# Reciprocal square roots for the group norm and the two token norms: activation function, refinement steps and semaphore chain reworked

A Trainium2 kernel in raw Bass, reviewed for correctness before it was run.

## The reference

~~~python
import numpy as np
import jax
import jax.numpy as jnp
def _softmax(x, axis=-1):
    return jax.nn.softmax(x, axis=axis)
def _gelu(x):
    return jax.nn.gelu(x, approximate=True)
def _silu(x):
    return jax.nn.silu(x)
def _sigmoid(x):
    return jax.nn.sigmoid(x)
def _layernorm(x, axis=-1, eps=1e-05):
    m = jnp.mean(x, axis=axis, keepdims=True)
    v = jnp.var(x, axis=axis, keepdims=True)
    return (x - m) / jnp.sqrt(v + eps)
def _scatter_add(tgt, idx, src, axis=0):
    return tgt.at[idx].add(src)
def _segment_sum(src, seg, n):
    return jax.ops.segment_sum(src, seg, n)
kernel_name = 'mk_conv_attn_hybrid_d2_conv_nchw128_r2_6cfd5d'
def setup_inputs(seed: int=0):
    np.random.seed(seed)
    _w = jnp.asarray
    def _rec_inputs():
        import jax
        import jax.numpy as jnp
        _gk = jax.random.key(seed)
        x = -0.000929 + 1 * jax.random.normal(jax.random.fold_in(_gk, 1), (2, 64, 32, 32), jnp.float32)
        return x
    x = _rec_inputs()
    def _L0_conv_setup():
        import jax, jax.numpy as jnp
        import numpy as np
        B, C, H, W = (2, 64, 32, 32)
        NUM_HEADS = 8
        GN_GROUPS = 8
        GN_EPS = 1e-05
        key = jax.random.key(seed)
        ks = jax.random.split(key, 11)
        s = 0.02
        return {'x': jax.random.normal(ks[0], (B, C, H, W), dtype=jnp.float32), 'Wq': jax.random.normal(ks[1], (C, C), dtype=jnp.float32) * s, 'bq': jnp.zeros((C,), dtype=jnp.float32), 'Wk': jax.random.normal(ks[2], (C, C), dtype=jnp.float32) * s, 'bk': jnp.zeros((C,), dtype=jnp.float32), 'Wv': jax.random.normal(ks[3], (C, C), dtype=jnp.float32) * s, 'bv': jnp.zeros((C,), dtype=jnp.float32), 'Wo': jax.random.normal(ks[4], (C, C), dtype=jnp.float32) * s, 'bo': jnp.zeros((C,), dtype=jnp.float32), 'gn_w': jnp.ones((C,), dtype=jnp.float32), 'gn_b': jnp.zeros((C,), dtype=jnp.float32)}
    _L0_conv_all = _L0_conv_setup()
    _L0_conv_in = {k: v for k, v in _L0_conv_all.items() if k in ('Wq', 'bq', 'Wk', 'bk', 'Wv', 'bv', 'Wo', 'bo', 'gn_w', 'gn_b')}
    del _L0_conv_all
    def _L1_attn_setup():
        import jax, jax.numpy as jnp
        import numpy as np
        B, N, D = (8, 1024, 64)
        N_LAYER, N_HEAD = (4, 8)
        PARAMS_STD = 0.05
        def _attention(V, Q, Z):
            n = Z.shape[1]
            Attn = jnp.einsum('bni,ij,bmj->bnm', Z, Q, Z)
            values = jnp.einsum('ij,bnj->bni', V, Z)
            return jnp.einsum('bnm,bmi->bni', Attn, values) / n
        key = jax.random.key(seed)
        kz, kv, kq = jax.random.split(key, 3)
        Z = jax.random.normal(kz, (B, N, D), dtype=jnp.float32)
        v_matrix = PARAMS_STD * jax.random.normal(kv, (N_LAYER, N_HEAD, 1, D, D), dtype=jnp.float32)
        q_matrix = PARAMS_STD * jax.random.normal(kq, (N_LAYER, N_HEAD, 1, D, D), dtype=jnp.float32)
        return {'Z': Z, 'v_matrix': v_matrix, 'q_matrix': q_matrix}
    _L1_attn_all = _L1_attn_setup()
    _L1_attn_in = {k: v for k, v in _L1_attn_all.items() if k in ('v_matrix', 'q_matrix')}
    del _L1_attn_all
    def _L1_ffn_setup():
        import jax, jax.numpy as jnp
        import numpy as np
        B, N, D, C, E, K = (8, 4096, 64, 64, 8, 2)
        key = jax.random.key(seed)
        k0, k1, k2 = jax.random.split(key, 3)
        x = jax.random.normal(k0, (B, N, D), dtype=jnp.float32)
        router_w = jax.random.normal(k1, (D, E), dtype=jnp.float32) * 0.05
        router_b = jnp.zeros((E,), dtype=jnp.float32)
        expert_w = jax.random.normal(k2, (E, D, C), dtype=jnp.float32) * (1.0 / np.sqrt(D))
        expert_b = jnp.zeros((E, C), dtype=jnp.float32)
        return {'x': x, 'router_w': router_w, 'router_b': router_b, 'expert_w': expert_w, 'expert_b': expert_b}
    _L1_ffn_all = _L1_ffn_setup()
    _L1_ffn_in = {k: v for k, v in _L1_ffn_all.items() if k in ('router_w', 'router_b', 'expert_w', 'expert_b')}
    del _L1_ffn_all
    return {'x': x, 'L0_conv_Wq': _L0_conv_in['Wq'], 'L0_conv_bq': _L0_conv_in['bq'], 'L0_conv_Wk': _L0_conv_in['Wk'], 'L0_conv_bk': _L0_conv_in['bk'], 'L0_conv_Wv': _L0_conv_in['Wv'], 'L0_conv_bv': _L0_conv_in['bv'], 'L0_conv_Wo': _L0_conv_in['Wo'], 'L0_conv_bo': _L0_conv_in['bo'], 'L0_conv_gn_w': _L0_conv_in['gn_w'], 'L0_conv_gn_b': _L0_conv_in['gn_b'], 'L1_attn_v_matrix': _L1_attn_in['v_matrix'], 'L1_attn_q_matrix': _L1_attn_in['q_matrix'], 'L1_ffn_router_w': _L1_ffn_in['router_w'], 'L1_ffn_router_b': _L1_ffn_in['router_b'], 'L1_ffn_expert_w': _L1_ffn_in['expert_w'], 'L1_ffn_expert_b': _L1_ffn_in['expert_b']}
def reference(x, L0_conv_Wq, L0_conv_bq, L0_conv_Wk, L0_conv_bk, L0_conv_Wv, L0_conv_bv, L0_conv_Wo, L0_conv_bo, L0_conv_gn_w, L0_conv_gn_b, L1_attn_v_matrix, L1_attn_q_matrix, L1_ffn_router_w, L1_ffn_router_b, L1_ffn_expert_w, L1_ffn_expert_b):
    import jax
    import jax.numpy as jnp
    def _L0_conv_ref(x, Wq, bq, Wk, bk, Wv, bv, Wo, bo, gn_w, gn_b):
        import jax, jax.numpy as jnp
        import numpy as np
        B, C, H, W = (2, 64, 32, 32)
        NUM_HEADS = 8
        GN_GROUPS = 8
        GN_EPS = 1e-05
        b, c, h, w = x.shape
        nh = NUM_HEADS
        dh = c // nh
        scale = dh ** (-0.5)
        x_seq = x.reshape(b, c, h * w).transpose(0, 2, 1)
        def proj(W, bias):
            y = jnp.einsum('bnc,dc->bnd', x_seq, W) + bias
            return y.reshape(b, -1, nh, dh).transpose(0, 2, 1, 3)
        q = proj(Wq, bq)
        k = proj(Wk, bk)
        v = proj(Wv, bv)
        attn = jnp.einsum('bhnd,bhmd->bhnm', q, k) * scale
        attn = jax.nn.softmax(attn, axis=-1)
        out = jnp.einsum('bhnm,bhmd->bhnd', attn, v)
        out = out.transpose(0, 2, 1, 3).reshape(b, -1, c)
        out = jnp.einsum('bnc,dc->bnd', out, Wo) + bo
        out = out.transpose(0, 2, 1).reshape(b, c, h, w)
        g = GN_GROUPS
        og = out.reshape(b, g, c // g, h, w)
        mean = jnp.mean(og, axis=(2, 3, 4), keepdims=True)
        var = jnp.var(og, axis=(2, 3, 4), keepdims=True)
        og = (og - mean) * jax.lax.rsqrt(var + GN_EPS)
        normed = og.reshape(b, c, h, w) * gn_w[None, :, None, None] + gn_b[None, :, None, None]
        return normed + x
    def _L1_attn_ref(Z, v_matrix, q_matrix):
        import jax, jax.numpy as jnp
        import numpy as np
        B, N, D = (8, 1024, 64)
        N_LAYER, N_HEAD = (4, 8)
        PARAMS_STD = 0.05
        def _attention(V, Q, Z):
            n = Z.shape[1]
            Attn = jnp.einsum('bni,ij,bmj->bnm', Z, Q, Z)
            values = jnp.einsum('ij,bnj->bni', V, Z)
            return jnp.einsum('bnm,bmi->bni', Attn, values) / n
        n_layer, n_head = (v_matrix.shape[0], v_matrix.shape[1])
        for i in range(n_layer):
            Zi = Z
            residues = jnp.zeros_like(Zi)
            for j in range(n_head):
                Vij = v_matrix[i, j, 0]
                Qij = q_matrix[i, j, 0]
                residues = residues + _attention(Vij, Qij, Zi)
            Z = Zi + residues / n_head
        return Z
    def _L1_ffn_ref(x, router_w, router_b, expert_w, expert_b):
        import jax, jax.numpy as jnp
        import numpy as np
        B, N, D, C, E, K = (8, 4096, 64, 64, 8, 2)
        router_probs = jax.nn.softmax(x @ router_w + router_b, axis=-1)
        top_p, top_i = jax.lax.top_k(router_probs, K)
        top_p = top_p / jnp.sum(top_p, axis=-1, keepdims=True)
        expert_out = jnp.einsum('bnd,edc->bnec', x, expert_w) + expert_b
        gathered = jnp.take_along_axis(expert_out, top_i[..., None], axis=2)
        return jnp.einsum('bnk,bnkc->bnc', top_p, gathered)
    def _gn(v, G=32, eps=1e-05):
        B_, C_, H_, W_ = v.shape
        g = v.reshape(B_, G, C_ // G, H_, W_)
        m = jnp.mean(g, axis=(2, 3, 4), keepdims=True)
        s = jnp.var(g, axis=(2, 3, 4), keepdims=True)
        return ((g - m) / jnp.sqrt(s + eps)).reshape(v.shape)
    def _ln_c(v, eps=1e-06):
        m = jnp.mean(v, axis=1, keepdims=True)
        s = jnp.var(v, axis=1, keepdims=True)
        return (v - m) / jnp.sqrt(s + eps)
    def _ln_t(v, eps=1e-05):
        m = jnp.mean(v, axis=-1, keepdims=True)
        s = jnp.var(v, axis=-1, keepdims=True)
        return (v - m) / jnp.sqrt(s + eps)
    def _to_tokens(v):
        B_, C_, H_, W_ = v.shape
        return v.reshape(B_, C_, H_ * W_).transpose(0, 2, 1)
    def _from_tokens(t, like):
        B_, C_, H_, W_ = like.shape
        return t.transpose(0, 2, 1).reshape(B_, C_, H_, W_)
    x = _L0_conv_ref(x, L0_conv_Wq, L0_conv_bq, L0_conv_Wk, L0_conv_bk, L0_conv_Wv, L0_conv_bv, L0_conv_Wo, L0_conv_bo, L0_conv_gn_w, L0_conv_gn_b)
    t = _to_tokens(x)
    t = t + _L1_attn_ref(_ln_t(t), L1_attn_v_matrix, L1_attn_q_matrix)
    t = t + _L1_ffn_ref(_ln_t(t), L1_ffn_router_w, L1_ffn_router_b, L1_ffn_expert_w, L1_ffn_expert_b)
    x = _from_tokens(t, x)
    return x
_drawn_inputs = setup_inputs
def setup_inputs(seed=0):
    import zlib
    import numpy as np
    out = dict(_drawn_inputs(seed))
    spreads = {'L0_conv_bq': (0.0, 0.8),
     'L0_conv_bk': (0.0, 0.8),
     'L0_conv_bv': (0.0, 0.1),
     'L0_conv_bo': (0.0, 0.1),
     'L0_conv_gn_w': (1.0, 0.2),
     'L0_conv_gn_b': (0.0, 0.1),
     'L1_ffn_router_b': (0.0, 0.1),
     'L1_ffn_expert_b': (0.0, 0.317)}
    factors = {'L0_conv_Wq': 6.742, 'L0_conv_Wk': 8.0, 'L0_conv_Wv': 4.363}
    for name, (base, spread) in spreads.items():
        noise = np.random.default_rng([zlib.crc32(name.encode()), seed]).standard_normal(out[name].shape)
        drawn = base * np.exp(spread * noise) if base else spread * noise
        out[name] = jnp.asarray(drawn.astype(out[name].dtype))
    for name, factor in factors.items():
        out[name] = (out[name] * factor).astype(out[name].dtype)
    return out
~~~

## The kernel before

This version passed the check below.

Parts that the change does not touch are left out, as marked.

~~~python
from contextlib import ExitStack
from concourse import mybir
ALU = mybir.AluOpType
ACT = mybir.ActivationFunctionType
AX_X = mybir.AxisListType.X
AX_XY = mybir.AxisListType.XY
AX_XYZ = mybir.AxisListType.XYZ
F32 = mybir.dt.float32
F32R = mybir.dt.float32r
BF16 = mybir.dt.bfloat16
U32 = mybir.dt.uint32
P = 128
B = 2
C = 64
N = 1024
H = 8
DH = C // H
NH = 512
HALVES = N // NH
TT = N // P
QB = 256
QT = QB // P
PP = H // 2
BLOCKS = [(b, pp, qh) for b in range(B) for pp in range(PP) for qh in range(HALVES)]
UNITS = TT * len(BLOCKS)
HT = NH // P
VW = 32
LAYERS = 4
NHEAD = 8
E = 8
SCALE = float(DH) ** -0.5
EPS = 1e-5
PARTS = 3
HG = 4
MAX_ROW = 96
SPLIT = 2
OPERAND_LOADS = 10
COMBOS = SPLIT * SPLIT
HEAD_AT = 64
TOP_ROW = COMBOS * DH
HALF_ROWS = 64
SCORE_ROWS = TOP_ROW + SPLIT
CHUNKS = (("q", 0), ("k", 0), ("k", 1), ("q", 1))
BY_POOL_CHUNK = 3
WARM_COLS = 256
SMALL_BANK = 3
FIRST_IDLE = 30
TOGETHER = 2
RUNS = UNITS // TOGETHER
RUNS_OF = TT // TOGETHER
PAIRS_OF = 2 * TOGETHER
PHASE = 3
VALUES_LAG = 4
MAX_BANKS = 4
ROWS_AHEAD = 3
LEAD = TT + 2
CATCH_UP = (0, 1)
V_TILES = {2: (0, 1), 5: (1, 3), 6: (3, 5), 7: (5, 7), 8: (7, 8)}
FILL = 8
DIRECT = 2
NORM_LAG = 3
NORM_GROUPS = ((0, 5), (5, 10), (10, 13))
TOKEN_RING = 10
NORM_AFTER = 5
LAST = len(BLOCKS) - 1
LATE = LAST - 2
ATTN_T_BANKS = (6, 0, 4)
ST_BANKS = (4, 5, 6)
WIDE_BANKS = (0, 4, 2)
WIDE_SMALL = 6
PV_BANK = 7
P_RING = 8
IN_REST = 10
IN_GATES = 12
PROJ_BANKS = (1, 3, 2)
CEN_BANKS = (0, 2, 4, 5)
QUARTER = N // P // 4
LN1_ORDER = (2, 3, 0, 1)
PIECES = ((0, 4), (4, 6), (6, 8))
YT_BANKS = (6, 7, 0, 1)
GT_BANKS = (2, 5)
GB_BANKS = (3, 4, 0, 1, 5, 2)
MOE_BANKS = (6, 7)
OUT_PIECES = ((0, NH), (NH, NH + QB), (NH + QB, N))
MOE = [(c, b, k) for c in range(2) for k in range(E // 2) for b in range(B)]
BY_POOL = [i for i in range(B, len(MOE) - B) if i % 3 == 2]
BY_DVE = [i for i in range(len(MOE)) if i not in BY_POOL]
SCALED = 6
def conv_attn_hybrid_kernel(nc, x, wqk, sel, wv, wo, cols, bv_row, vt, q_pairs, router, expw, expb, rb_row, consts, cbf, ones, out):
    with ExitStack() as ctx:
        def sb(name, shape, dt=F32):
            return ctx.enter_context(nc.sbuf_tensor(name, shape, dt))
        def sem(name):
            return ctx.enter_context(nc.semaphore(name))
        parts_dram = nc.dram_tensor("parts_scratch", (B, SPLIT, P, N), F32, kind="Internal").ap()
        psum = ctx.enter_context(nc.psum_tensor("psum", [P, 8, 512], F32))
# ... lines 97 to 194 left out
        S = {n: sem(n) for n in names}
# ... lines 196 to 219 left out
        FIRST_WIDE = min(g for g in range(RUNS) if not max_jobs(g))
        WIDE_PAIR = PAIRS_OF * FIRST_WIDE
# ... lines 222 to 241 left out
        ST_JOBS = [("max_r", 0, 0)]
# ... lines 243 to 272 left out
        def _(sp):
            sp.dma_start(x_sb[:, 0:NH], x[:, 0:NH]).then_inc(S["in_x0"], 16)
            sp.dma_start(consts_sb[:, 0, :], consts[:, 0:P]).then_inc(S["in_eye"], 16)
            sp.dma_start(cols_sb[:], cols).then_inc(S["in_cols"], 16)
            sp.dma_start(x_sb[:, NH:], x[:, NH:]).then_inc(S["in_x1"], 16)
            sp.dma_start(wv_sb[:], wv).then_inc(S["in_v"], 16)
# ... lines 279 to 355 left out
        def _(pe):
# ... lines 357 to 669 left out
            for l in range(LAYERS):
# ... lines 671 to 688 left out
                if l < LAYERS - 1:
                    by_image(6, gram, w_l).then_inc(S["u_full"], 1)
                    by_image(7, w_l, tt_l if l else eye2_sb).then_inc(S["tt_full"], 1)
                    pe.wait_ge(S["u_ready"], l + 1)
                    by_image(5, w_l, u_l).then_inc(S["gram_full"], 1)
# ... lines 694 to 705 left out
            for i in range(4):
                pe.wait_ge(S["t2_ready"], i // 2 + 1 if i < 3 else 3)
                for t in range(QUARTER * i, QUARTER * (i + 1)):
                    last = nc.tensor.matmul(cen2[:, t, 0:P + B * E], t2[:, t * P:(t + 1) * P], cen_rw[:],
# ... lines 710 to 779 left out
        def _(pool):
# ... lines 781 to 804 left out
            pool.wait_ge(S["rep_act"], len(CHUNKS) + 1)
            nc.gpsimd.tensor_tensor(qop[:, 0, NH:], rep_q1[:], rep_part[:, BY_POOL_CHUNK, :], ALU.add).then_inc(S["rep_pool"], 1)
            chain = [3]
            def link(ins):
                chain[0] += 1
                ins.then_inc(S["pool_chain"], 1)
                pool.wait_ge(S["pool_chain"], chain[0])
            split_done = {}
            def split(first, parts, rest_, last_inc):
                link(nc.gpsimd.tensor_copy(parts[0], first))
                link(nc.gpsimd.tensor_tensor(rest_, first, parts[0], ALU.subtract))
                link(nc.gpsimd.tensor_copy(parts[1], rest_))
                nc.gpsimd.tensor_tensor(parts[2], rest_, parts[1], ALU.subtract).then_inc(S[last_inc], 1)
                split_done[last_inc] = split_done.get(last_inc, 0) + 1
                pool.wait_ge(S[last_inc], split_done[last_inc])
            def normalize(blk):
# ... lines 821 to 823 left out
                nc.gpsimd.tensor_tensor(dst.rearrange("p t (h d) -> p t h d", h=2),
                                        o_tok[:, blk % TOKEN_RING, :, 0:DH].rearrange("p (t h) d -> p t h d", h=2),
                                        rden[:, blk % TOKEN_RING, :, :].rearrange("p t (h o) -> p t h o", o=1)
                                        .broadcast_to([P, HT, 2, DH]), ALU.mult).then_inc(S["normed"], 1)
            for blk in range(len(BLOCKS)):
                for first, end in divided_at(blk):
# ... lines 830 to 833 left out
                if blk < DIRECT or blk == LAST:
# ... lines 835 to 838 left out
                    top = wide[:, :, :, TOP_ROW:TOP_ROW + 1]
                    link(nc.gpsimd.tensor_copy(top, value))
                    nc.gpsimd.tensor_tensor(wide[:, :, :, TOP_ROW + 1:TOP_ROW + 2], value, top.bitcast(F32),
                                            ALU.subtract).then_inc(S["max_split"], 1)
                else:
                    if blk >= DIRECT + 2:
                        pool.wait_ge(S["st_full"], st_index["max_t", blk - 2, 0] + 1)
                    value = negmax[:, i, :].rearrange("p (h t) -> p h t", h=2)
                    top, low = (max_part[:, i, :, k, :] for k in range(SPLIT))
                    link(nc.gpsimd.tensor_copy(top.bitcast(F32R), value))
                    nc.gpsimd.tensor_tensor(low.bitcast(F32R), value, top, ALU.subtract).then_inc(S["max_split"], 1)
                pool.wait_ge(S["max_split"], blk + 1)
                if blk == 0:
# ... lines 852 to 854 left out
                    nc.gpsimd.tensor_tensor(v_at, v_at,
                                            bv_sb[:].rearrange("p (o h d) -> p o h d", o=1, d=DH).broadcast_to([P, TT, B * H, DH]),
                                            ALU.add).then_inc(S["v_ready"], 1)
                    pool.wait_ge(S["v_ready"], 1)
                if blk == DIRECT:
# ... lines 860 to 862 left out
                    pool.wait_ge(S["gate_zeroed"], 1)
                for hf in range(HALVES if blk == 1 else 0):
                    at = slice(hf * NH, (hf + 1) * NH)
                    pool.wait_ge(S["st_done"], st_index["qk", hf, 0] + 1)
                    link(nc.gpsimd.tensor_copy(part[0][:, 1, at].bitcast(F32R), rest[:, 1, at]))
                    nc.gpsimd.tensor_tensor(part[1][:, 1, at].bitcast(F32R), rest[:, 1, at], part[0][:, 1, at],
                                            ALU.subtract).then_inc(S["parts1"], 1)
# ... lines 870 to 872 left out
                if blk == 11:
                    pool.wait_ge(S["in_eye"], 16)
                    pool.wait_ge(S["in_rest"], 16 * IN_REST)
                    nc.gpsimd.tensor_tensor(off_avg, ident, neg_avg, ALU.add).then_inc(S["off_avg_ready"], 1)
                    pool.wait_ge(S["in_gates"], 16 * IN_GATES)
                    split(expb_sb[:], [expb_part[:, s, :] for s in range(3)], expb_rest[:], "expb_split")
            for n, i in enumerate(BY_POOL):
# ... lines 880 to 885 left out
                nc.gpsimd.tensor_tensor(scaled[:, i % SCALED, :], gate_copy[:, n % 2, :],
                                        yt2[:, b, c * NH:(c + 1) * NH], ALU.mult).then_inc(S["scaled_pool"], 1)
                pool.wait_ge(S["scaled_pool"], n + 1)
        @block.scalar
        def _(act):
            act.dma_start(wqk_sb[:, 0, :], wqk[:, 0, :]).then_inc(S["in_w"], 16)
            act.wait_ge(S["warm"], 1)
            nc.scalar.activation(warm[:, 1:2], warm[:, 0:1], ACT.Exp).then_inc(S["warm"], 1)
            act.wait_ge(S["w_rep_zero"], 1)
            act.wait_ge(S["in_w"], 16)
            for i in range(2):
                nc.scalar.activation(rep_rows(w_rep, 1, i), head_weights(1, i), ACT.Copy).then_inc(S["k_rep_ready"], 1)
            def first_part(i, first, end):
                what, hf = CHUNKS[i]
                w = int(what == "k")
                nc.scalar.activation(rep_part[:, i, first:end].bitcast(F32R), psum[:, 4 + i, first:end], ACT.Identity,
                                     bias=rep_cols[:, 4 + w:5 + w], scale=rep_cols[:, 2 + w:3 + w]).then_inc(S["rep_act"], 1)
            act.wait_ge(S["rep_cols_ready"], 2)
            act.wait_ge(S["rep_full"], 2)
# ... lines 905 to 911 left out
            nc.scalar.activation(rep_q1[:], psum[:, 4 + BY_POOL_CHUNK, :], ACT.Identity,
                                 bias=rep_cols[:, 0:1]).then_inc(S["rep_act"], 1)
            act.wait_ge(S["in_cols"], 16)
            for hf in range(HALVES):
                act.wait_ge(S["qk_full"], hf + 1)
                at = slice(hf * NH, (hf + 1) * NH)
                nc.scalar.activation(part[0][:, 0, at].bitcast(F32R), psum[:, 4 + hf, :], ACT.Identity,
                                     bias=cols_sb[:, 0:1]).then_inc(S["parts0_in"], 1)
                nc.scalar.activation(rest[:, 0, at], psum[:, 4 + hf, :], ACT.Identity,
                                     bias=cols_sb[:, 0:1]).then_inc(S["parts0_in"], 1)
            act.wait_ge(S["zeroed_v"], 1)
            for hf in range(2):
# ... lines 924 to 930 left out
                    act.wait_ge(S["late_t_full"], 1)
                elif blk >= 2:
                    act.wait_ge(S["st_full"], st_index["out_t", blk - 2, 0] + 1)
                nc.scalar.activation(o_sb[:, blk % 2, :], psum[:, PV_BANK, 0:QB], ACT.Copy).then_inc(S["o_copied"], 1)
            for q, (kind, n, h) in enumerate(ST_JOBS):
                act.wait_ge(S["st_full"], q + 1)
                bank = st_banks(q)[0]
                if kind == "unit":
                    act.wait_ge(S["pv_done"], n - P_RING + 1)
                    last = nc.scalar.activation(probs[:, n % P_RING, :, :], psum[:, bank:bank + 2, :], ACT.Exp, scale=SCALE)
                elif kind == "scores":
                    if n >= P_RING:
                        act.wait_ge(S["pv_done"], n - P_RING + 1)
                    last = nc.scalar.activation(probs[:, n % P_RING, h, :], psum[:, bank, :], ACT.Exp, scale=SCALE)
                elif kind == "max_r":
                    b, pp, qh = BLOCKS[n]
                    for i in range(2):
                        at = HEAD_AT * i + TOP_ROW
                        last = nc.scalar.activation(qop[at:at + SPLIT, b * PP + pp, qh * NH:(qh + 1) * NH],
                                                    psum[at:at + SPLIT, bank, :], ACT.Copy)
                        if i == 0:
                            last.then_inc(S["first_row_in"], 1)
                elif kind == "max_t":
                    if n >= DIRECT + 2:
                        act.wait_ge(mrow_in[n % 2], 32 * ((n - DIRECT) // 2))
                    last = nc.scalar.activation(max_row[:, n % 2, :], psum[0:SPLIT * 2 * HT, bank, 0:P], ACT.Copy)
                elif kind == "qk":
                    last = nc.scalar.activation(rest[:, 1, n * NH:(n + 1) * NH], psum[:, bank, :], ACT.Identity,
                                                bias=cols_sb[:, 0:1])
                else:
                    if n >= TOKEN_RING:
                        act.wait_ge(S["normed"], n + 1 - TOKEN_RING)
                    last = nc.scalar.activation(o_tok[:, n % TOKEN_RING, :, :],
                                                psum[:, bank, 0:QT * P].rearrange("p (a v) -> p a v", v=VW)[:, :, 0:DH + 1],
                                                ACT.Copy)
                last.then_inc(S["st_done"], 1)
                if q in copies_behind:
                    copy_output(copies_behind[q])
            copy_output(LAST)
            nc.scalar.activation(warm[:, 1:2], warm[:, 0:1], ACT.Sqrt).then_inc(S["warm"], 1)
            act.wait_ge(S["attn_t_full"], 3)
            first, end = PIECES[2]
            nc.scalar.activation(attn_t[:, first * P:end * P], psum[:, ATTN_T_BANKS[2], 0:(end - first) * P],
                                 ACT.Copy).then_inc(S["attn_t_by_act"], 1)
            act.wait_ge(S["crw_full"], 1)
            nc.scalar.activation(cen_rw[:, P:], psum[:, 6, 0:B * E], ACT.Copy).then_inc(S["crw_ready"], 1)
            def roots(i, n):
                act.wait_ge(S["var_ready"], i)
                nc.scalar.activation(root[:, 0:n], ssq[:, 0:n], ACT.Sqrt, bias=eps_col[:], scale=1.0 / C).then_inc(S["root_ready"], 1)
            act.wait_ge(S["off_full"], 1)
            nc.scalar.activation(off_sq[:], psum[:, 4, 0:1], ACT.Square).then_inc(S["off_sq_ready"], 1)
            act.wait_ge(S["eps_ready"], 1)
            act.wait_ge(S["var_full"], 1)
            nc.scalar.activation(root[:, 0:1], psum[:, 5, 0:1], ACT.Sqrt, bias=eps_col[:]).then_inc(S["root_ready"], 1)
            for n, i in enumerate(LN1_ORDER):
                act.wait_ge(S["cen1_full"], n + 1)
                nc.scalar.activation(sq[:, QUARTER * i:QUARTER * (i + 1), :],
                                     psum[:, CEN_BANKS[i], 0:QUARTER * P].rearrange("p (t c) -> p t c", c=P),
                                     ACT.Square).then_inc(S["sq1_ready"], 1)
            roots(1, TT * B)
            for l in range(LAYERS):
                act.wait_ge(S["gv_full"], 2 * l + 1)
                for k in range(0, NHEAD // 2, 2):
                    nc.scalar.activation(gv[:, 0, k:k + 2, :],
                                         psum[:, 7, k * C:(k + 2) * C].rearrange("p (j c) -> p j c", c=C),
                                         ACT.Copy).then_inc(S["gv_act"], 1)
                act.wait_ge(S["tt_full"], l + 1)
                nc.scalar.activation(tt_l[:] if l < LAYERS - 1 else tt_f[:], psum[:, 7, 0:C],
                                     ACT.Copy).then_inc(S["tt_ready"], 1)
                if l < 2:
                    act.wait_ge(S["zt_full"], l + 1)
                    nc.scalar.activation(z_t[:, l * NH:(l + 1) * NH], psum[:, PROJ_BANKS[l], :], ACT.Copy).then_inc(S["zt_ready"], 1)
            for i in range(4):
                act.wait_ge(S["cen2_full"], i + 1)
                at = slice(QUARTER * i, QUARTER * (i + 1))
                nc.scalar.activation(sq[:, at, :], cen2[:, at, 0:P], ACT.Square).then_inc(S["sq2_ready"], 1)
            roots(2, TT * B)
            nc.scalar.activation(warm[:, 1:2], warm[:, 0:1], ACT.Exp).then_inc(S["warm"], 1)
            act.wait_ge(S["logits_read"], 1)
            for t in range(TT):
                if t == TT - 3:
                    act.wait_ge(S["delta_ready"], 1)
                    nc.scalar.activation(ed[:], dlt[:], ACT.Exp).then_inc(S["exp2_ready"], 1)
                for b in range(B):
                    nc.scalar.activation(y[:, t, b, :, :],
                                         cen2[:, t:t + 1, b * C:(b + 1) * C].broadcast_to([P, 2, C]), ACT.Copy,
                                         scale=rstd[:, t * B + b:t * B + b + 1]).then_inc(S["y_ready"], 1)
            for i in range(4):
                c, b = divmod(i, 2)
                act.wait_ge(S["yt_full"], i + 1)
                nc.scalar.activation(yt2[:, b, c * NH:(c + 1) * NH], psum[:, YT_BANKS[i], :],
                                     ACT.Copy).then_inc(S["yt_ready"], 1)
            act.wait_ge(S["gt_full"], 2)
# ... lines 1024 to 1032 left out
        def _(dve):
            V = nc.vector
            chain = [0]
            def link(ins):
                chain[0] += 1
                ins.then_inc(S["dve_chain"], 1)
                dve.wait_ge(S["dve_chain"], chain[0])
            V.memset(idle[:].bitcast(U32), 0).then_inc(S["idle_ready"], 1)
            V.memset(warm[:], 0.0).then_inc(S["warm"], 1)
            V.memset(w_rep[:], 0.0).then_inc(S["w_rep_zero"], 1)
            V.memset(fill[:, 0, :], 1.0).then_inc(S["fill_ready"], 1)
            V.memset(tops[:], 0.0).then_inc(S["tops_zero"], 1)
            V.memset(eps_col[:], EPS).then_inc(S["eps_ready"], 1)
            dve.wait_ge(S["w_rep_zero"], 1)
            dve.wait_ge(S["in_w"], 16)
# ... lines 1048 to 1055 left out
            by_row = ident.rearrange("p (i r d) -> p i r d", i=2, d=DH)
            V.tensor_reduce(rep_cols[:, 2:3], by_head[:, :, 2 * DH:4 * DH], AX_XY, ALU.add,
                            negate=True).then_inc(S["marks_ready"], 1)
            V.tensor_reduce(rep_cols[:, 3:4], by_row[:, :, 1:4:2, :], AX_XYZ, ALU.add,
                            negate=True).then_inc(S["marks_ready"], 1)
            dve.wait_ge(S["tops_zero"], 1)
            V.tensor_reduce(tops[:, 1:2], by_head[:, :, TOP_ROW:SCORE_ROWS], AX_XY, ALU.add).then_inc(S["marks_ready"], 1)
            dve.wait_ge(S["marks_ready"], 3)
            dve.wait_ge(S["small_full"], 1)
            V.tensor_tensor(rep_cols[:, 4:5], psum[:, SMALL_BANK, 0:1], rep_cols[:, 2:3], ALU.mult).then_inc(S["rep_cols_ready"], 1)
            V.scalar_tensor_tensor(out=rep_cols[:, 5:6], in0=psum[:, SMALL_BANK, 1:2], scalar=tops[:, 1:2],
                                   in1=rep_cols[:, 3:4], op0=ALU.add, op1=ALU.mult).then_inc(S["rep_cols_ready"], 1)
            V.tensor_tensor(rep_cols[:, 0:2], psum[:, SMALL_BANK, 0:2], tops[:], ALU.add).then_inc(S["rep_cols_ready"], 1)
            dve.wait_ge(S["rep_full"], 1)
            dve.wait_ge(S["rep_cols_ready"], 1)
            V.tensor_scalar(rep_part[:, 0, 0:QB].bitcast(F32R), psum[:, 4, 0:QB], rep_cols[:, 2:3], rep_cols[:, 4:5],
                            ALU.mult, ALU.add).then_inc(S["rep_part_ready"], 1)
            dve.wait_ge(S["rep_cols_ready"], 3)
            dve.wait_ge(S["rep_part_ready"], 1)
            def second_part(i, first, end):
                what, hf = CHUNKS[i]
                w = int(what == "k")
                V.scalar_tensor_tensor(out=(kop if w else qop)[:, 0, hf * NH + first:hf * NH + end],
                                       in0=psum[:, 4 + i, first:end], scalar=rep_cols[:, w:w + 1],
                                       in1=rep_part[:, i, first:end], op0=ALU.add, op1=ALU.add).then_inc(S["rep_dve"], 1)
            second_part(0, 0, QB)
            dve.wait_ge(S["rep_act"], 1)
# ... lines 1083 to 1087 left out
            def denominators(blk):
                for first, end in divided_at(blk):
                    dve.wait_ge(S["st_done"], st_index["out_t", end - 1, 0] + 1)
                    at = slice(first % TOKEN_RING, first % TOKEN_RING + end - first)
                    if end > TOKEN_RING:
                        dve.wait_ge(S["normed"], end - TOKEN_RING)
                    V.reciprocal(rden[:, at, :, :].rearrange("p k t h -> p k (t h)"),
                                 o_tok[:, at, :, DH]).then_inc(S["rden_ready"], end - first)
            def both_halves(blk):
# ... lines 1097 to 1120 left out
            def divided(blk, bank):
                b, pp, qh = BLOCKS[blk]
                o = psum[:, bank, 0:QT * P].rearrange("p (t h v) -> p t h v", t=HT, h=2)
                link(V.reciprocal(rden[:, blk % TOKEN_RING, :, :], o[:, :, :, DH]))
                return V.tensor_tensor(attn[:, qh * HT:(qh + 1) * HT, b, pp * 2 * DH:(pp + 1) * 2 * DH]
                                       .rearrange("p t (h d) -> p t h d", h=2), o[:, :, :, 0:DH],
                                       rden[:, blk % TOKEN_RING, :, :].rearrange("p t (h o) -> p t h o", o=1)
                                       .broadcast_to([P, HT, 2, DH]), ALU.mult)
            def late_normalize(blk):
                dve.wait_ge(S["late_t_full"], blk - LATE + 1)
                dve.wait_ge(S["normed"], blk + 1 - TOKEN_RING)
                divided(blk, WIDE_SMALL).then_inc(S["late_normed"], 1)
            late_copy(LATE)
            dve.wait_ge(S["late_rows_full"], 1)
            b, pp, qh = BLOCKS[LAST]
            for h in range(2):
                at = HEAD_AT * h + TOP_ROW
                V.tensor_copy(qop[at:at + SPLIT, b * PP + pp, qh * NH:(qh + 1) * NH],
                              psum[at:at + SPLIT, WIDE_SMALL, :]).then_inc(S["late_row_in"], 1)
            late_normalize(LATE)
            late_copy(LATE + 1)
            dve.wait_ge(S["rep_full"], len(CHUNKS))
            dve.wait_ge(S["qk_full"], HALVES)
            dve.wait_ge(S["v_full"], 2)
            dve.wait_ge(S["st_full"], st_index["qk", 1, 0] + 1)
            V.tensor_scalar(x_sb[:], x_sb[:], cols_sb[:, 3:4], None, ALU.add).then_inc(S["x_shifted"], 1)
            late_normalize(LATE + 1)
            def copy_channels(i):
                first, end = PIECES[i]
                dve.wait_ge(S["attn_t_full"], i + 1)
                V.tensor_copy(attn_t[:, first * P:end * P],
                              psum[:, ATTN_T_BANKS[i], 0:(end - first) * P]).then_inc(S["attn_t_copied"], 1)
            def statistics(i):
                first, end = PIECES[i]
                dve.wait_ge(S["proj_full"], i + 1)
                for n in range(first // QT, end // QT):
                    at = n * QB - first * P
                    last = V.bn_stats(bn[:, n, :], psum[:, PROJ_BANKS[i], at:at + QB])
                return last
            copy_channels(0)
            dve.wait_ge(S["last_full"], 1)
            dve.wait_ge(S["normed"], LAST + 1 - TOKEN_RING)
            divided(LAST, ATTN_T_BANKS[1]).then_inc(S["last_normed"], 1)
            copy_channels(1)
            statistics(0)
            statistics(1)
            link(statistics(2))
            V.bn_aggr(mv[:], bn[:].rearrange("p a b -> p (a b)")).then_inc(S["mean_ready"], 1)
            dve.wait_ge(S["mean_full"], 1)
            V.tensor_copy(neg_mean[:], psum[:, 0, 0:1]).then_inc(S["neg_mean_ready"], 1)
            def reciprocal_root(i, variance, scale, out, n):
                v, y0, w = var_eps[:, 0:n], root[:, 0:n], newton[:, 0:n]
                if i == 0:
                    dve.wait_ge(S["root_ready"], 1)
                    V.reciprocal(y0, y0).then_inc(S["dve_chain"], 1)
                    chain[0] += 1
                    V.tensor_scalar(v, variance, scale, EPS, ALU.mult, ALU.add).then_inc(S["dve_chain"], 1)
                    chain[0] += 1
                    dve.wait_ge(S["dve_chain"], chain[0])
                else:
                    link(V.tensor_scalar(v, variance, scale, EPS, ALU.mult, ALU.add))
                    dve.wait_ge(S["root_ready"], i + 1)
                    link(V.reciprocal(y0, y0))
                link(V.tensor_tensor(w, y0, y0, ALU.mult))
                link(V.scalar_tensor_tensor(out=w, in0=w, scalar=-0.5, in1=v, op0=ALU.mult, op1=ALU.mult))
                return V.scalar_tensor_tensor(out=out, in0=w, scalar=1.5, in1=y0, op0=ALU.add, op1=ALU.mult)
            link(reciprocal_root(0, psum[:, 5, 0:1], 1.0, grstd[:], 1))
            link(V.tensor_tensor(gain[:], grstd[:], cols_sb[:, 2:3], ALU.mult))
            dve.wait_ge(S["x_shifted"], 1)
            for i in LN1_ORDER:
                at = slice(i * QB, (i + 1) * QB)
                piece = i - 1 if i >= 2 else 0
                dve.wait_ge(S["centred"], (3, 1, 2)[piece])
                V.scalar_tensor_tensor(out=t1[:, at], in0=psum[:, PROJ_BANKS[piece], at.start - PIECES[piece][0] * P:at.stop - PIECES[piece][0] * P],
                                       scalar=gain[:], in1=x_sb[:, at], op0=ALU.mult, op1=ALU.add).then_inc(S["t1_ready"], 1)
            def token_rstd(norm):
                for n, i in enumerate(LN1_ORDER if norm == 1 else range(4)):
                    dve.wait_ge(S[f"sq{norm}_ready"], n + 1)
                    last = V.tensor_reduce(ssq[:, 4 * i:4 * i + 4],
                                           sq[:, QUARTER * i:QUARTER * (i + 1), :].rearrange("p t (b c) -> p (t b) c", b=B),
                                           AX_X, ALU.add)
                last.then_inc(S["var_ready"], 1)
                dve.wait_ge(S["var_ready"], norm)
                return reciprocal_root(norm, ssq[:], 1.0 / C, rstd[:], TT * B)
            link(token_rstd(1))
            for i in range(4):
                V.tensor_tensor(z[:, QUARTER * i:QUARTER * (i + 1), :].rearrange("p t (b c) -> p t b c", b=B),
                                psum[:, CEN_BANKS[i], 0:QUARTER * P].rearrange("p (t b c) -> p t b c", b=B, c=C),
                                rstd[:, 4 * i:4 * i + 4].rearrange("p (t b o) -> p t b o", b=B, o=1)
                                .broadcast_to([P, QUARTER, B, C]), ALU.mult).then_inc(S["z_ready"], 1)
            dve.wait_ge(S["gram0_full"], 1)
            V.tensor_copy(gram[:], psum[:, 6, 0:C]).then_inc(S["gram_ready"], 1)
            for l in range(LAYERS):
                dve.wait_ge(S["gv_full"], 2 * l + 2)
                for k in range(0, NHEAD // 2, 2):
                    V.tensor_copy(gv[:, 1, k:k + 2, :],
                                  psum[:, 5, k * C:(k + 2) * C].rearrange("p (j c) -> p j c", c=C)).then_inc(S["gv_dve"], 1)
                dve.wait_ge(S["m_full"], l + 1)
                V.tensor_scalar(w_l[:], psum[:, 4, 0:C], 1.0 / (N * NHEAD), None, ALU.mult).then_inc(S["w_ready"], 1)
                if l < LAYERS - 1:
                    dve.wait_ge(S["u_full"], l + 1)
                    V.tensor_copy(u_l[:], psum[:, 6, 0:C]).then_inc(S["u_ready"], 1)
                    dve.wait_ge(S["gram_full"], l + 1)
                    V.tensor_copy(gram[:], psum[:, 5, 0:C]).then_inc(S["gram_ready"], 1)
            for first, size in ((0, NH), (NH, QB), (NH + QB, QB)):
                dve.wait_ge(S["attn2_full"], first // NH + 1)
                V.tensor_tensor(t2[:, first:first + size], psum[:, first // NH, first % NH:first % NH + size],
                                t1[:, first:first + size], ALU.add).then_inc(S["t2_ready"], 1)
            token_rstd(2).then_inc(S["rstd_ready"], 1)
            dve.wait_ge(S["rstd_ready"], 1)
            G8 = TT * B // 2
            def halves(step):
                for c in range(2):
                    dve.wait_ge(S["dve_chain"], chain[0] - 1)
                    chain[0] += 1
                    step(c).then_inc(S["dve_chain"], 1)
            def of(v, c):
                return v[:, c * G8:(c + 1) * G8]
            def over_e(v, c):
                return of(v, c).rearrange("p (a o) -> p a o", o=1).broadcast_to([P, G8, E])
            def over_tokens(v):
                return v[:].rearrange("p (o e) -> p o e", o=1).broadcast_to([P, G8, E])
            dve.wait_ge(S["in_rest"], 16 * IN_REST)
            V.tensor_tensor(lg[:].rearrange("p (t b) e -> p t b e", b=B),
                            cen2[:, :, P:P + B * E].rearrange("p t (b e) -> p t b e", b=B),
                            rstd[:].rearrange("p (t b o) -> p t b o", b=B, o=1).broadcast_to([P, TT, B, E]),
                            ALU.mult).then_inc(S["logits_read"], 1)
            dve.wait_ge(S["logits_read"], 1)
            halves(lambda c: V.tensor_tensor(of(lg, c), of(lg, c), over_tokens(rb_sb), ALU.add))
            def largest_of(logits, largest):
                halves(lambda c: V.tensor_reduce(of(largest, c), of(logits, c), AX_X, ALU.max))
            def weigh_places(logits, largest):
                halves(lambda c: V.tensor_tensor(of(cand, c), of(logits, c), over_e(largest, c), ALU.is_equal))
                halves(lambda c: V.tensor_tensor(of(cand, c), of(cand, c), over_tokens(weight_sb), ALU.mult))
                halves(lambda c: V.tensor_reduce(of(pick, c), of(cand, c), AX_X, ALU.max))
            def one_hot(hot):
# ... lines 1257 to 1260 left out
            halves(lambda c: V.scalar_tensor_tensor(out=of(lg2, c), in0=of(hot1, c), scalar=-3e38, in1=of(lg, c),
                                                    op0=ALU.mult, op1=ALU.add))
            largest_of(lg2, m2)
            dve.wait_ge(S["dve_chain"], chain[0])
            V.tensor_tensor(dlt[:], m2[:], m1[:], ALU.subtract).then_inc(S["delta_ready"], 1)
            weigh_places(lg2, m2)
            dve.wait_ge(S["exp2_ready"], 1)
            V.tensor_scalar(gate1[:], ed[:], 1.0, None, ALU.add).then_inc(S["share_ready"], 1)
            one_hot(hot2)
            dve.wait_ge(S["share_ready"], 1)
            V.reciprocal(gate1[:], gate1[:]).then_inc(S["share_ready"], 1)
            halves(lambda c: V.tensor_tensor(of(hot2, c), of(hot2, c), over_e(ed, c), ALU.mult))
            halves(lambda c: V.tensor_tensor(of(gates, c), of(hot1, c), of(hot2, c), ALU.add))
            dve.wait_ge(S["share_ready"], 2)
            halves(lambda c: V.tensor_tensor(of(gates, c), of(gates, c), over_e(gate1, c), ALU.mult))
            dve.wait_ge(S["gate_zeroed"], 1)
            def by_tile(v, c):
# ... lines 1278 to 1283 left out
            for c in range(2):
                dve.wait_ge(S["dve_chain"], chain[0] - 1 + c)
                V.tensor_tensor(gp(2, c), by_tile(gate_rest, c), gp(1, c), ALU.subtract).then_inc(S["gate_split"], 1)
            dve.wait_ge(S["gt_full"], 1)
            V.tensor_copy(gate_t[:, 0:NH], psum[:, GT_BANKS[0], 0:NH // 2].bitcast(BF16)).then_inc(S["gt0_ready"], 1)
            for n, i in enumerate(BY_DVE):
# ... lines 1290 to 1294 left out
                V.tensor_tensor(scaled[:, i % SCALED, :], psum[:, GB_BANKS[i % len(GB_BANKS)], :],
                                yt2[:, b, c * NH:(c + 1) * NH], ALU.mult).then_inc(S["scaled_dve"], 1)
                if i == BY_DVE[-3]:
                    dve.wait_ge(S["moe_done"], len(MOE) // 2)
                    V.tensor_tensor(res[:, 0:NH], psum[:, MOE_BANKS[0], :], t2[:, 0:NH], ALU.add).then_inc(S["out_done"], 1)
            dve.wait_ge(S["moe_done"], len(MOE))
            for first, end in OUT_PIECES[1:]:
                V.tensor_tensor(res[:, first:end], psum[:, MOE_BANKS[1], first - NH:end - NH], t2[:, first:end],
                                ALU.add).then_inc(S["out_done"], 1)
def kernel(**inputs):
    import numpy as np
# ... lines 1306 to 1321 left out
    cols = np.stack([by_channel(get["bq"], get["bk"])[:, 0]] + [np.tile(get[n], B) for n in ("bo", "gn_w", "gn_b")], 1)
    bv_row = np.broadcast_to(np.tile(get["bv"], B), (P, P))
    v, q = get["attn_v_matrix"][:, :, 0], get["attn_q_matrix"][:, :, 0]
    by_parity = v.reshape(LAYERS, NHEAD // 2, 2, C, C)
    vt = np.tile(by_parity.transpose(4, 0, 2, 1, 3).reshape(C, LAYERS, 2, NHEAD // 2 * C), (B, 1, 1, 1))
# ... lines 1327 to 1330 left out
    expb[:3 * B * E] = np.tile(diag(get["ffn_expert_b"]), (3, 1))
# ... lines 1332 to 1336 left out
    consts = np.concatenate([eye, centre, -avg, avg, diag(np.ones((C, C), f32)), eye * (N * NHEAD),
                             np.broadcast_to(np.arange(E, 0, -1, dtype=f32), (P, E)), np.tile(np.eye(C, dtype=f32), (B, 1))], 1)
# ... lines 1339 to 1356 left out
    for name, a in dict(x=x, wqk=wqk, sel=take.astype(bf), wv=diag(get["Wv"].T.copy()), wo=diag(get["Wo"].T.copy()), cols=cols, bv_row=bv_row, vt=vt,
# ... lines 1358 to 1361 left out
        args.append(nc.dram_tensor(f"in_{name}", a.shape, mybir.dt.from_np(a.dtype), kind="ExternalInput").ap())
    args.append(nc.dram_tensor("out", (P, N), F32, kind="ExternalOutput").ap())
# ... lines 1364 to 1367 left out
~~~

## The change

The scalar engine now produces 1/sqrt(var + eps) directly with `Abs_reciprocal_sqrt`, so the vector engine no longer takes a reciprocal of a square root at any of the three norms. One Newton step on the vector engine still refines each seed. The factor -0.5 is folded into `var_eps` for the token norms. For the group norm, the step and the multiplication by `gn_w` are fused into four short instructions that end in `gain`. The table warm-up runs the same function on `eps_col`, because the reciprocal root of the zero in `warm` would be infinite.

~~~diff
--- before.py
+++ after.py
@@ -966,23 +966,23 @@
                 last.then_inc(S["st_done"], 1)
                 if q in copies_behind:
                     copy_output(copies_behind[q])
             copy_output(LAST)
-            nc.scalar.activation(warm[:, 1:2], warm[:, 0:1], ACT.Sqrt).then_inc(S["warm"], 1)
+            act.wait_ge(S["eps_ready"], 1)
+            nc.scalar.activation(warm[:, 1:2], eps_col[:], ACT.Abs_reciprocal_sqrt).then_inc(S["warm"], 1)
             act.wait_ge(S["attn_t_full"], 3)
             first, end = PIECES[2]
             nc.scalar.activation(attn_t[:, first * P:end * P], psum[:, ATTN_T_BANKS[2], 0:(end - first) * P],
                                  ACT.Copy).then_inc(S["attn_t_by_act"], 1)
             act.wait_ge(S["crw_full"], 1)
             nc.scalar.activation(cen_rw[:, P:], psum[:, 6, 0:B * E], ACT.Copy).then_inc(S["crw_ready"], 1)
             def roots(i, n):
                 act.wait_ge(S["var_ready"], i)
-                nc.scalar.activation(root[:, 0:n], ssq[:, 0:n], ACT.Sqrt, bias=eps_col[:], scale=1.0 / C).then_inc(S["root_ready"], 1)
+                nc.scalar.activation(root[:, 0:n], ssq[:, 0:n], ACT.Abs_reciprocal_sqrt, bias=eps_col[:], scale=1.0 / C).then_inc(S["root_ready"], 1)
             act.wait_ge(S["off_full"], 1)
             nc.scalar.activation(off_sq[:], psum[:, 4, 0:1], ACT.Square).then_inc(S["off_sq_ready"], 1)
-            act.wait_ge(S["eps_ready"], 1)
             act.wait_ge(S["var_full"], 1)
-            nc.scalar.activation(root[:, 0:1], psum[:, 5, 0:1], ACT.Sqrt, bias=eps_col[:]).then_inc(S["root_ready"], 1)
+            nc.scalar.activation(root[:, 0:1], psum[:, 5, 0:1], ACT.Abs_reciprocal_sqrt, bias=eps_col[:]).then_inc(S["root_ready"], 1)
             for n, i in enumerate(LN1_ORDER):
                 act.wait_ge(S["cen1_full"], n + 1)
                 nc.scalar.activation(sq[:, QUARTER * i:QUARTER * (i + 1), :],
                                      psum[:, CEN_BANKS[i], 0:QUARTER * P].rearrange("p (t c) -> p t c", c=P),
@@ -1167,26 +1167,22 @@
             link(statistics(2))
             V.bn_aggr(mv[:], bn[:].rearrange("p a b -> p (a b)")).then_inc(S["mean_ready"], 1)
             dve.wait_ge(S["mean_full"], 1)
             V.tensor_copy(neg_mean[:], psum[:, 0, 0:1]).then_inc(S["neg_mean_ready"], 1)
-            def reciprocal_root(i, variance, scale, out, n):
-                v, y0, w = var_eps[:, 0:n], root[:, 0:n], newton[:, 0:n]
-                if i == 0:
-                    dve.wait_ge(S["root_ready"], 1)
-                    V.reciprocal(y0, y0).then_inc(S["dve_chain"], 1)
-                    chain[0] += 1
-                    V.tensor_scalar(v, variance, scale, EPS, ALU.mult, ALU.add).then_inc(S["dve_chain"], 1)
-                    chain[0] += 1
-                    dve.wait_ge(S["dve_chain"], chain[0])
-                else:
-                    link(V.tensor_scalar(v, variance, scale, EPS, ALU.mult, ALU.add))
-                    dve.wait_ge(S["root_ready"], i + 1)
-                    link(V.reciprocal(y0, y0))
-                link(V.tensor_tensor(w, y0, y0, ALU.mult))
-                link(V.scalar_tensor_tensor(out=w, in0=w, scalar=-0.5, in1=v, op0=ALU.mult, op1=ALU.mult))
-                return V.scalar_tensor_tensor(out=out, in0=w, scalar=1.5, in1=y0, op0=ALU.add, op1=ALU.mult)
-            link(reciprocal_root(0, psum[:, 5, 0:1], 1.0, grstd[:], 1))
-            link(V.tensor_tensor(gain[:], grstd[:], cols_sb[:, 2:3], ALU.mult))
+            def reciprocal_roots(norm):
+                link(V.tensor_scalar(var_eps[:], ssq[:], -0.5 / C, -0.5 * EPS, ALU.mult, ALU.add))
+                dve.wait_ge(S["root_ready"], norm + 1)
+                link(V.tensor_tensor(newton[:], root[:], root[:], ALU.mult))
+                link(V.tensor_tensor(newton[:], newton[:], var_eps[:], ALU.mult))
+                return V.scalar_tensor_tensor(out=rstd[:], in0=newton[:], scalar=1.5, in1=root[:], op0=ALU.add, op1=ALU.mult)
+            y0, w, h = root[:, 0:1], newton[:, 0:1], newton[:, 1:2]
+            dve.wait_ge(S["root_ready"], 1)
+            V.scalar_tensor_tensor(out=w, in0=y0, scalar=-0.5, in1=y0, op0=ALU.mult, op1=ALU.mult).then_inc(S["dve_chain"], 1)
+            V.tensor_tensor(h, y0, cols_sb[:, 2:3], ALU.mult).then_inc(S["dve_chain"], 1)
+            chain[0] += 2
+            dve.wait_ge(S["dve_chain"], chain[0] - 1)
+            link(V.scalar_tensor_tensor(out=w, in0=psum[:, 5, 0:1], scalar=EPS, in1=w, op0=ALU.add, op1=ALU.mult))
+            link(V.scalar_tensor_tensor(out=gain[:], in0=w, scalar=1.5, in1=h, op0=ALU.add, op1=ALU.mult))
             dve.wait_ge(S["x_shifted"], 1)
             for i in LN1_ORDER:
                 at = slice(i * QB, (i + 1) * QB)
                 piece = i - 1 if i >= 2 else 0
@@ -1200,9 +1196,9 @@
                                            sq[:, QUARTER * i:QUARTER * (i + 1), :].rearrange("p t (b c) -> p (t b) c", b=B),
                                            AX_X, ALU.add)
                 last.then_inc(S["var_ready"], 1)
                 dve.wait_ge(S["var_ready"], norm)
-                return reciprocal_root(norm, ssq[:], 1.0 / C, rstd[:], TT * B)
+                return reciprocal_roots(norm)
             link(token_rstd(1))
             for i in range(4):
                 V.tensor_tensor(z[:, QUARTER * i:QUARTER * (i + 1), :].rearrange("p t (b c) -> p t b c", b=B),
                                 psum[:, CEN_BANKS[i], 0:QUARTER * P].rearrange("p (t b c) -> p t b c", b=B, c=C),
~~~

## The check

The check is the build for the chip, then a run in the instruction-level simulator with its race detector on. The run must end, and the outputs must be finite and agree with the reference within bounds. The ways it can end:

A. it passes
B. a data race: two accesses to the same memory (SBUF, PSUM or DRAM) that nothing orders, a PSUM bank conflict among them
C. a semaphore race: a wait that different increments can meet, or an increment or clear that is not ordered with a wait and can change what the wait sees
D. deadlock or hang: instructions wait on each other for ever, whether the build finds the cycle, the simulator stops, or the run times out
E. NaN or inf turns up in an output or on the way
F. wrong values: finite, but they differ from the reference by more than the check allows
G. a read of memory that was never written or still holds another tile's data, or an access out of bounds
H. the build refuses the kernel: no space, an operand or instruction that the hardware rules do not allow, or a check of the builder such as low-precision accumulation
I. the chip stops the program with an error

## The review, before the run

**Algebra.**
- Group norm: `w = (y0*-0.5)*y0`, then `w = (var+EPS)*w`, then `gain = (w+1.5)*h` with `h = y0*gn_w`. This equals gn_w·y0·(1.5 − 0.5·y0²·(var+eps)), the Newton step for a reciprocal root.
- Token norms: `var_eps = ssq*(-0.5/C) - 0.5*EPS`, `newton = root²·var_eps`, `rstd = (newton+1.5)*root`. This is the same step with the sign and the half folded in.
- A seed error e becomes about 1.5e². A seed off by 1e-4 ends near 1.5e-8, so a table-grade seed is enough.

**Non-finite values.** The warm-up reads `eps_col`, which gives about 316, not `warm[:, 0:1]`, which is 0. The real inputs are a mean of squares plus 1e-5, so the argument stays positive.

**`eps_col`.** DVE's opening memset increments `eps_ready`. `act.wait_ge(S["eps_ready"], 1)` moved up, before the warm-up, and still precedes both `bias=eps_col[:]` uses on the same engine. DVE signals it before any wait of its own, so no cycle forms. `S["warm"]` gets the same number of increments.

**`dve_chain`, the part to count.** Let the chain stand at X.
- `w` and `h` raise it to X+2, and `chain[0] += 2` agrees.
- `dve.wait_ge(S["dve_chain"], chain[0] - 1)` waits for X+1. Both increments come from the in-order vector queue, so X+1 means `w` has finished.
- The existing `halves` helper uses the same wait with two increments pending.
- The next `link` waits for X+3, which also covers `h` before `gain` reads it. The last `link` waits for X+4, so `gain` is complete before `t1`.

**`root`.**
- ACT writes column 0 after `var_full`. DVE reads it after `root_ready` 1, in `w` and `h`.
- ACT's next write, `roots(1, ...)`, waits for `var_ready` 1. DVE raises that only after the linked `gain`, so both reads are finished.
- `link(token_rstd(1))` completes the reads of norm 1 before DVE can raise `var_ready` to 2.
- `root_ready` still reaches 1, 2 and 3, and the waits are 1 and `norm + 1`, which is 2 and 3.
- DVE no longer writes `root`, which removes one hazard.

**`newton`, `var_eps`.** Columns 0 and 1 of `newton` serve as `w` and `h`. They are read under links before norm 1 overwrites the tile. The old code already used 16 columns of `newton`, `var_eps` and `root`. Whole-tile use matches `rstd[:]` and `ssq[:]` if all have `TT * B` columns; the allocation lines are not shown.

**PSUM bank 5.** DVE reads `psum[:, 5, 0:1]` after `root_ready` 1, so both PE's write and ACT's read are over. The read is linked before any `t1_ready`. Centring into bank 5 (`CEN_BANKS[3]`) needs `t1` data, so it comes later. The instruction has one PSUM input, which respects the PSUM page's limit of one tensor input from PSUM per VectorE instruction.

**Other inputs.** `cols_sb` was already read by DVE in the shift of `x_sb`, well before `h`. `grstd` and `reciprocal_root` have no remaining use in the visible code. The new locals `w` and `y0` shadow nothing visible, and `h` only rebinds the variable of the earlier loop `for h in range(2)`, which is not used afterwards.

**Least trust.** The function `Abs_reciprocal_sqrt` itself deserves the least. The Trainium skill's "ScalarE: Activation LUTs" warns about `Rsqrt` and `Reciprocal`, not this member. It remains to be shown that the builder and simulator both accept it. The shape of `warm` against the [P, 1] `eps_col` is hidden too; a one-partition `warm` would be refused, though [P, 2] is the natural choice. A rounding change could also flip a near-tied top-2 expert, but the change is of order 1e-7, which makes that unlikely over 2048 tokens.

Chances: A 84%, B 2%, C 1%, D 1%, E 1%, F 4%, G 1%, H 5%, I 1%.

Forecast: A

## The result

The version passed the check. It also gave the right result on a Trainium2 chip.

## An earlier try

An earlier version of this change failed with a data race:

~~~text
PsumBankConflict: PSUM bank conflict (core 0): Activation READ(psum) and the earlier DVE READ(psum) both use PSUM bank 5, partitions 0-31, and nothing orders them: the earlier instruction is DVE instruction #316 and engine Activation is only synchronized with DVE instructions through #314. Two engines may not access one 2048-byte PSUM bank within the same 32-partition quadrant at the same time, reads included and whether or not their bytes overlap (here partitions 0-127 on DVE and 0-127 on Activation): the bank is one single-ported RAM per partition and the hardware does not arbitrate. On trn2 the NEFF runs to completion and NRT reports TRAINIUM_NC_ERROR_TYPE_PSUM_COLLISION (NRT_EXEC_COMPLETED_WITH_ERR, code 1004), a colliding read can return corrupted data and a colliding Activation or DVE write is mostly dropped; measured for every pairing of a PE write, an Activation read or write and a DVE read or write in one block, clean across quadrants and across banks. Order the two with a semaphore wait, or put them on different banks. (neuron-cc's scheduler fences such pairs, in a pass concourse does not run; Tile serializes the accesses to each PSUM bank.)
[cut]
~~~

From that version to this one:

~~~diff
--- before.py
+++ after.py
@@ -1168,25 +1168,26 @@
             V.bn_aggr(mv[:], bn[:].rearrange("p a b -> p (a b)")).then_inc(S["mean_ready"], 1)
             dve.wait_ge(S["mean_full"], 1)
             V.tensor_copy(neg_mean[:], psum[:, 0, 0:1]).then_inc(S["neg_mean_ready"], 1)
             def reciprocal_roots(norm):
                 link(V.tensor_scalar(var_eps[:], ssq[:], -0.5 / C, -0.5 * EPS, ALU.mult, ALU.add))
                 dve.wait_ge(S["root_ready"], norm + 1)
                 link(V.tensor_tensor(newton[:], root[:], root[:], ALU.mult))
                 link(V.tensor_tensor(newton[:], newton[:], var_eps[:], ALU.mult))
                 return V.scalar_tensor_tensor(out=rstd[:], in0=newton[:], scalar=1.5, in1=root[:], op0=ALU.add, op1=ALU.mult)
-            v, y0, w = var_eps[:, 0:1], root[:, 0:1], newton[:, 0:1]
-            dve.wait_ge(S["var_full"], 1)
-            link(V.tensor_scalar(v, psum[:, 5, 0:1], EPS, -0.5, ALU.add, ALU.mult))
+            y0, w, h = root[:, 0:1], newton[:, 0:1], newton[:, 1:2]
             dve.wait_ge(S["root_ready"], 1)
-            link(V.scalar_tensor_tensor(out=w, in0=y0, scalar=v, in1=y0, op0=ALU.mult, op1=ALU.mult))
-            link(V.scalar_tensor_tensor(out=w, in0=w, scalar=1.5, in1=y0, op0=ALU.add, op1=ALU.mult))
-            link(V.tensor_tensor(gain[:], w, cols_sb[:, 2:3], ALU.mult))
+            V.scalar_tensor_tensor(out=w, in0=y0, scalar=-0.5, in1=y0, op0=ALU.mult, op1=ALU.mult).then_inc(S["dve_chain"], 1)
+            V.tensor_tensor(h, y0, cols_sb[:, 2:3], ALU.mult).then_inc(S["dve_chain"], 1)
+            chain[0] += 2
+            dve.wait_ge(S["dve_chain"], chain[0] - 1)
+            link(V.scalar_tensor_tensor(out=w, in0=psum[:, 5, 0:1], scalar=EPS, in1=w, op0=ALU.add, op1=ALU.mult))
+            link(V.scalar_tensor_tensor(out=gain[:], in0=w, scalar=1.5, in1=h, op0=ALU.add, op1=ALU.mult))
             dve.wait_ge(S["x_shifted"], 1)
             for i in LN1_ORDER:
                 at = slice(i * QB, (i + 1) * QB)
                 piece = i - 1 if i >= 2 else 0
                 dve.wait_ge(S["centred"], (3, 1, 2)[piece])
                 V.scalar_tensor_tensor(out=t1[:, at], in0=psum[:, PROJ_BANKS[piece], at.start - PIECES[piece][0] * P:at.stop - PIECES[piece][0] * P],
                                        scalar=gain[:], in1=x_sb[:, at], op0=ALU.mult, op1=ALU.add).then_inc(S["t1_ready"], 1)
             def token_rstd(norm):
                 for n, i in enumerate(LN1_ORDER if norm == 1 else range(4)):
~~~

## Which parts matter

Each of these was run through the same check:

- the change without its part at lines 970 to 970 (from `nc.scalar.activation(warm[:, 1:2], warm[:, 0:1], ACT.Sqrt).then_inc(S[`) of the kernel before: passed the check
- the change without its part at lines 979 to 984 (from `nc.scalar.activation(root[:, 0:n], ssq[:, 0:n], ACT.Sqrt, bias=eps_col`) of the kernel before: gave wrong values ("output 0 (2, 64, 32, 32): relative error 8.534e+00 (under 2e-2 is asked for); farthest at (1, 18, 17, 19): 139.77818298339844 for 1.3168690204620361")

## Why

The riskiest place is PSUM bank 5, and the earlier try decides it. There DVE ran `dve.wait_ge(S["var_full"], 1)` and then read `psum[:, 5, 0:1]`. ACT's last wait before its activation on `psum[:, 5, 0:1]` is also for `var_full`. That semaphore ordered both engines after the variance was produced, but not after each other. The tool reported "Activation READ(psum) and the earlier DVE READ(psum) both use PSUM bank 5" with "nothing orders them". That these are the two reads it names follows from the bank, the engines and the diff; the message does not print the source line.

In this version the first DVE instructions use only SBUF and come after `dve.wait_ge(S["root_ready"], 1)`. ACT's read of bank 5 is the very instruction that carries `.then_inc(S["root_ready"], 1)`. When DVE reaches `in0=psum[:, 5, 0:1]`, ACT's read has therefore finished. Two reads conflict as much as a read and a write do, because the message says "reads included and whether or not their bytes overlap". After that, the PSUM read is inside `link`, so it completes before `gain` and before any `t1_ready`.

The second place is the formula shared by the two engines. The run with lines 979 to 984 left out kept `ACT.Sqrt` for the roots while DVE used the new steps. It gave "relative error 8.534e+00". With v = var + eps, the step y·(1.5 − 0.5·v·y²) refines y ≈ 1/sqrt(v). Given y = sqrt(v), it yields sqrt(v)·(1.5 − 0.5·v²), which is not a reciprocal root. Dropping `V.reciprocal` on DVE and changing the function on ACT are thus one change in two halves. The opposite half, the new function with the old DVE code, was not run.

The third place is the hand-counted chain. From X, `w` and `h` raise `dve_chain` to X+2, and `chain[0] += 2` says the same. Waiting for `chain[0] - 1` means X+1, so `w` is done. The next `link` waits for X+3, which covers `h` as well. Had the code added 1 instead of 2, that first wait would ask for X, already reached, and the `link` after it would pass at X+2 before its own instruction had finished. This slip was not run.

`root`, `newton` and `var_eps` are reused safely. ACT's second write to `root` waits for `var_ready`, which DVE raises only after the linked `gain`. The second norm comes after `link(token_rstd(1))`.

For this check the warm-up matters less than it looks; its effect on time was not measured. Without the part at line 970 the kernel passed. That run kept `ACT.Sqrt` on `warm` and had no visible ACT wait on `eps_ready` at all, since the other part still removed the later one. Some other order therefore covers `eps_col`. A likely one is `act.wait_ge(S["rep_cols_ready"], 2)`, which DVE raises after the memset in program order.

The evidence does not settle how accurate the seed is or whether the Newton step is needed. Nor does it show what `Abs_reciprocal_sqrt` of the zero in `warm` would have done. None of these was run.

## On a chip

This version also gave the right result on a Trainium2 chip, so the values are not left open for this kernel on the inputs that were run. In general a simulator pass leaves open whether the right table set is active: by the Trainium skill's "ScalarE: Activation LUTs", a function missing from the active set raises no fault and writes a wrong, smooth result. Nothing shown compares the simulator's seed with the chip's.

## The review in hindsight

The forecast was right. The step that decided it is the one on bank 5: "DVE reads `psum[:, 5, 0:1]` after `root_ready` 1, so both PE's write and ACT's read are over." That is exactly the order the earlier try lacked. The review asked about ACT's read as well as PE's write, which is the question a check limited to writers would have skipped.

The algebra paragraph was also confirmed: it derived the Newton step for a reciprocal root, and the run with `ACT.Sqrt` left in shows that the step does not work on a square-root seed.

One point can be added. The review closed `eps_col`, rightly, by the moved `eps_ready` wait alone. The run without line 970 passed with no such wait visible on ACT, so the order is covered a second time. Following ACT's earlier wait on `rep_cols_ready` back to DVE's opening memsets would have suggested this. The conclusion was unaffected. The place named as least trusted, the activation function itself, turned out to be accepted.

## What to carry to other kernels

When a change moves a read of PSUM earlier to save time, list every engine that reads that bank, not only the writer. Two readers on different engines released by the same producer semaphore are not ordered with each other by that semaphore, and the earlier try failed on exactly that. Let the second reader wait on the first reader's completion. When one engine's function and another engine's formula change together, check the pair algebraically, since either half can be wrong without the other.
